# A change to a kernel

A Trainium2 kernel in raw Bass. Each change is traced through the code before it is run; then its result is given, and at the end why.

## The inputs

From the reference program:

~~~python
kernel_name = 'mk_adaln_ffn_d1_seqx_r8_919c57'
~~~

The reference program's inputs, by name, type and shape:

~~~text
x: float32 [16, 128, 128]
fside_Bx1x1024x16_0: float32 [16, 1, 128, 16]
cond_1024: float32 [16, 128]
L0_cond_W: float32 [128, 128]
L0_cond_fc_bias: float32 [128]
L0_ffn_gate_w: float32 [16, 128]
L0_ffn_up_w: float32 [16, 512, 128]
L0_ffn_up_b: float32 [16, 512]
L0_ffn_gw: float32 [16, 512, 128]
L0_ffn_gb: float32 [16, 512]
L0_ffn_down_w: float32 [16, 128, 512]
L0_ffn_down_b: float32 [16, 128]
L0_ffn_sh_gate_w: float32 [256, 128]
L0_ffn_sh_up_w: float32 [256, 128]
L0_ffn_sh_down_w: float32 [128, 256]
~~~

## The kernel

This version passes the check below.

~~~python
from contextlib import ExitStack
import concourse.bass as bass
from concourse import mybir
ALU = mybir.AluOpType
ACT = mybir.ActivationFunctionType
AX_X = mybir.AxisListType.X
F32 = mybir.dt.float32
BF16 = mybir.dt.bfloat16
I32 = mybir.dt.int32
P = 128
B = 16
T = B * P
R = 16
E = 16
CAP = T * 2 // E
CT = CAP // P
F = 512
FC = F // P
SH = 256
SC = SH // P
K = P // E
CH = T // K
HB = CH // P
ROW = P + E
UPPER = [4.0 ** (6 - n) for n in range(7)]
LOWER = [4.0 ** (7 - n) / 65536 for n in range(8)]
STEPS = len(UPPER) + len(LOWER)
C_WT, C_COND, C_FCB = 0, 128, 144
C_FIRST = C_FCB + 1
C_GATE, C_ID, C_J, C_UNIT = C_FIRST, C_FIRST + 240, C_FIRST + 368, C_FIRST + 369
C_NEXT = C_UNIT + 3 * STEPS
C_N = C_NEXT + 3 * STEPS
WARM = 8
SEARCHED = 7
GATE_AT = P - E
B_ONES, B_HALF, B_LOW, B_IOTA = 0, P, 2 * P, 3 * P
B_BLK = B_IOTA + P * B
B_N = B_BLK + E * B
S_G, S_U, S_D = 0, SH, 2 * SH
S_N = 3 * SH
G_G, G_U, G_GB, G_UB = 0, F, 2 * F, 2 * F + FC
G_N = 2 * F + 2 * FC
def moe_program(nc, xT, x, fsT, cf, cb, shw, wgu, wd, down_b, out):
    ctx = ExitStack()
    with ctx:
        def sb(name, shape, dt=F32):
            return ctx.enter_context(nc.sbuf_tensor(name, shape, dt))
        def sem(name):
            return ctx.enter_context(nc.semaphore(name))
        table = nc.dram_tensor("h_and_scores", (T, ROW), F32, kind="Internal").ap()
        xT_sb = sb("xT_sb", [P, B, P])
        x_sb = sb("x_sb", [P, B, P])
        fsT_sb = sb("fsT_sb", [R, B, P])
        cf_sb = sb("cf_sb", [P, C_N])
        cb_sb = sb("cb_sb", [P, B_N], BF16)
        sh_sb = sb("sh_sb", [P, S_N])
        db_sb = sb("db_sb", [P, E, P])
        wgu_sb = [sb(f"wgu{i}", [P, G_N]) for i in range(2)]
        wd_sb = [sb(f"wd{i}", [P, FC, P]) for i in range(2)]
        biasT = sb("biasT", [P, B])
        weff = sb("weff", [P, B, P])
        hT = sb("hT", [P, T])
        hrow = sb("hrow", [P, B, ROW])
        score = sb("score", [P, CH])
        cand = sb("cand", [P, 3])
        place = sb("place", [P, 1])
        place4 = sb("place4", [P, 1])
        passed = sb("passed", [P, 3])
        fine = sb("fine", [P, CH])
        signs = sb("signs", [P, CH])
        low_half = sb("low_half", [P, CH])
        hits = sb("hits", [P, 3, CH])
        cnt = sb("cnt", [P, 3], BF16)
        warm = sb("warm", [P, P], BF16)
        spare = sb("spare", [P, 2])
        rank_cnt = sb("rank_cnt", [P, 3], BF16)
        above = sb("above", [P, CH])
        equal = sb("equal", [P, CH])
        zeros = sb("zeros", [P, CH])
        ranks = sb("ranks", [P, 2, CH])
        slot = sb("slot", [P, CH])
        second = sb("second", [P, E, B])
        row_of = sb("row_of", [P, E, B], BF16)
        parts = sb("parts", [P, 2, E, B], BF16)
        sh_silu = sb("sh_silu", [P, SH])
        sh_up = sb("sh_up", [P, SH])
        sh_act = sb("sh_act", [P, SH])
        sh_y = sb("sh_y", [P, P])
        first = sb("first", [P, B, P])
        onehot = [sb(f"onehot{i}", [P, P, B], BF16) for i in range(2)]
        parts_of = [sb(f"parts_of{i}", [P, CT, 4, B], BF16) for i in range(2)]
        idx_all = sb("idx_all", [P, E, CT], I32)
        idx_g = [sb(f"idx_g{i}", [P, CT], I32) for i in range(2)]
        idx_s = [sb(f"idx_s{i}", [P, CT], I32) for i in range(2)]
        rows = [sb(f"rows{i}", [P, CT, ROW]) for i in range(2)]
        weight = sb("weight", [P, E, CT])
        xinT = [sb(f"xinT{i}", [P, CAP]) for i in range(2)]
        silu = sb("silu", [P, FC, CAP])
        act_sb = [sb(f"act{i}", [P, FC, CAP]) for i in range(2)]
        y_raw = sb("y_raw", [P, CT, P])
        y_sb = [sb(f"y{i}", [P, CT, P]) for i in range(2)]
        bank = [ctx.enter_context(nc.psum_tensor(f"bank{i}", [P, 512], F32)) for i in range(8)]
        WT = cf_sb[:, C_WT:C_WT + P]
        ident = cf_sb[:, C_ID:C_ID + P]
        token = cf_sb[:, C_J:C_J + 1]
        ones = cb_sb[:, B_ONES:B_ONES + P]
        half = cb_sb[:, B_HALF:B_HALF + P]
        halves = score[:].bitcast(mybir.dt.uint16).rearrange("p (c two) -> p c two", two=2)
        lower = cb_sb[:, B_LOW:B_LOW + P]
        iota = cb_sb[:, B_IOTA:B_IOTA + P * B].rearrange("p (m b) -> p m b", b=B)
        block_at = cb_sb[:, B_BLK:B_BLK + E * B].rearrange("p (e b) -> p e b", b=B)
        ld_fs, ld_wt, ld_cf, ld_cb, warm_ready = (
            sem("ld_fs"), sem("ld_wt"), sem("ld_cf"), sem("ld_cb"), sem("warm_ready"))
        ld_x = [sem(f"ld_x{g}") for g in range(4)]
        ld_sh, ld_xrow, ld_db = sem("ld_sh"), sem("ld_xrow"), sem("ld_db")
        ld_wgu = [sem(f"ld_wgu{i}") for i in range(2)]
        ld_wd = [sem(f"ld_wd{i}") for i in range(2)]
        bias_ready, lowrank_ready, weff_ready = sem("bias_ready"), sem("lowrank_ready"), sem("weff_ready")
        y_ready, h_ready, hrow_T, hrow_ready = sem("y_ready"), sem("h_ready"), sem("hrow_T"), sem("hrow_ready")
        logits_ready, score_ready, scoreT, hscore_ready = (
            sem("logits_ready"), sem("score_ready"), sem("scoreT"), sem("hscore_ready"))
        counted, counted_act, summed, cand_ready, fine_ready, low_ready = (
            sem("counted"), sem("counted_act"), sem("summed"), sem("cand_ready"), sem("fine_ready"), sem("low_ready"))
        sh_gu, sh_silu_ready, sh_up_ready, sh_act_ready, sh_down, sh_y_ready, first_ready = (
            sem("sh_gu"), sem("sh_silu_ready"), sem("sh_up_ready"), sem("sh_act_ready"), sem("sh_down"),
            sem("sh_y_ready"), sem("first_ready"))
        rank_counted, offs_ready, slot_ready, slotT, chain = (
            sem("rank_counted"), sem("offs_ready"), sem("slot_ready"), sem("slotT"), sem("chain"))
        parts_ready, pool_turn, second_ready = sem("parts_ready"), sem("pool_turn"), sem("second_ready")
        table_done = [sem(f"table_done{i}") for i in range(2)]
        first_done = [sem(f"first_done{i}") for i in range(2)]
        onehot_ready, idx_summed, idx_ready = sem("onehot_ready"), sem("idx_summed"), sem("idx_ready")
        gathered = [sem(f"gathered{i}") for i in range(2)]
        scattered = [sem(f"scattered{i}") for i in range(2)]
        xin_T, xin_ready = sem("xin_T"), sem("xin_ready")
        gu_ready, silu_ready, act_ready = sem("gu_ready"), sem("silu_ready"), sem("act_ready")
        down_ready, y_read, y_done = sem("down_ready"), sem("y_read"), sem("y_done")
        def loads(s, e):
            return e // 2 * s + s
        UNROLL = 4
        TURNS = (E - 4) // UNROLL
        block = ctx.enter_context(nc.Block())
        @block.sync
        def _(sp):
            sp.dma_start(fsT_sb[:], fsT).then_inc(ld_fs, 16)
            for g in range(4):
                sp.dma_start(xT_sb[:, 4 * g:4 * g + 4, :], xT[:, 4 * g:4 * g + 4, :]).then_inc(ld_x[g], 16)
            sp.dma_start(cf_sb[:, C_FIRST:], cf[:, C_FIRST:]).then_inc(ld_cf, 16)
            sp.dma_start(cb_sb[:], cb).then_inc(ld_cb, 16)
            sp.dma_start(sh_sb[:], shw).then_inc(ld_sh, 16)
            sp.dma_start(x_sb[:], x).then_inc(ld_xrow, 16)
            for e in range(2):
                sp.dma_start(wgu_sb[e][:], wgu[e]).then_inc(ld_wgu[e], 16)
                sp.dma_start(wd_sb[e][:], wd[e]).then_inc(ld_wd[e], 16)
            sp.dma_start(db_sb[:], down_b.partition_broadcast(P)).then_inc(ld_db, 16)
            sp.wait_ge(hrow_ready, 4)
            sp.wait_ge(hscore_ready, 1)
            trows = table.rearrange("(b p) c -> p b c", p=P)
            for n in range(2):
                sp.dma_start(trows[:, 8 * n:8 * n + 8, :], hrow[:, 8 * n:8 * n + 8, :]).then_inc(table_done[n], 16)
            orows = out.rearrange("b p c -> p b c")
            for n in range(2):
                sp.wait_ge(first_ready, 8 * n + 8)
                sp.dma_start(orows[:, 8 * n:8 * n + 8, :], first[:, 8 * n:8 * n + 8, :]).then_inc(first_done[n], 16)
            def load_gu(e, p):
                sp.wait_ge(act_ready, e * FC - FC)
                sp.dma_start(wgu_sb[p][:], wgu[bass.ds(e, 1)].rearrange("o p c -> (o p) c")).then_inc(ld_wgu[p], 16)
            def load_d(e, p):
                sp.wait_ge(down_ready, e - 1)
                sp.dma_start(wd_sb[p][:], wd[bass.ds(e, 1)].rearrange("o p c d -> (o p) c d")).then_inc(ld_wd[p], 16)
            with sp.Fori(0, (E - 2) // 2) as i:
                for u in range(2):
                    load_gu(i * 2 + (2 + u), u)
                    load_d(i * 2 + (2 + u), u)
            for s in scattered:
                sp.wait_ge(s, 16 * CT * E // 2)
        @block.tensor
        def _(pe):
            def keep_warm(n):
                for _ in range(n):
                    pe.matmul(bank[7][:, :], warm[:], warm[:, None, :].broadcast_to([P, 4, P]),
                              start=True, stop=True)
            pe.wait_ge(warm_ready, 1)
            keep_warm(WARM)
            def low_rank(g):
                for n in range(4):
                    f = fsT_sb[:, 4 * g + n, :]
                    mm = pe.matmul(bank[g][:, n * P:(n + 1) * P], f, f, start=True, stop=True)
                mm.then_inc(lowrank_ready, 1)
            def project(g):
                pe.wait_ge(weff_ready, g + 1)
                pe.wait_ge(ld_x[g], 16)
                for n in range(4):
                    mm = pe.matmul(bank[4 + g][:, n * P:(n + 1) * P], weff[:, 4 * g + n, :],
                                   xT_sb[:, 4 * g + n, :], start=True, stop=True)
                mm.then_inc(y_ready, 1)
            def logits(g):
                for k in range(g * 4 // HB, (g + 1) * 4 // HB):
                    pe.wait_ge(h_ready, max(HB * (k + 1), 4))
                    at = C_GATE + GATE_AT - E * k
                    mm = pe.matmul(bank[4][:, 0:CH], cf_sb[:, at:at + P], hT[:, k * CH:(k + 1) * CH],
                                   start=(k == 0), stop=(k == K - 1))
                if g == 3:
                    mm.then_inc(logits_ready, 1)
            def h_rows(g):
                for b in range(4 * g, 4 * g + 4):
                    tr = pe.transpose(bank[g][:, b % 4 * P:(b % 4 + 1) * P], hT[:, b * P:(b + 1) * P], ident)
                tr.then_inc(hrow_T, 1)
            pe.wait_ge(ld_fs, 16)
            low_rank(0)
            low_rank(1)
            project(0)
            low_rank(2)
            project(1)
            low_rank(3)
            project(2)
            pe.wait_ge(ld_cf, 16)
            logits(0)
            project(3)
            h_rows(0)
            for g in range(1, 4):
                logits(g)
                h_rows(g)
            def shared_in(t):
                if t:
                    pe.wait_ge(sh_up_ready, t)
                for c in range(2 * SC):
                    mm = pe.matmul(bank[1][:, c * P:(c + 1) * P], sh_sb[:, c * P:(c + 1) * P],
                                   hT[:, t * P:(t + 1) * P], start=True, stop=True)
                mm.then_inc(sh_gu, 1)
            def shared_out(t):
                pe.wait_ge(sh_act_ready, t + 1)
                if t:
                    pe.wait_ge(sh_y_ready, t)
                for c in range(SC):
                    mm = pe.matmul(bank[2][:, 0:P], sh_act[:, c * P:(c + 1) * P],
                                   sh_sb[:, S_D + c * P:S_D + (c + 1) * P], start=(c == 0), stop=(c == SC - 1))
                mm.then_inc(sh_down, 1)
            def sum_counts(n):
                pe.wait_ge(counted, n + 1)
                pe.matmul(bank[0][:, 0:2], ones, cnt[:, 0:2], start=True, stop=True)
                pe.wait_ge(counted_act, n + 1)
                pe.matmul(bank[0][:, 2:3], half, cnt[:, 2:3], start=True, stop=True).then_inc(summed, 1)
            pe.wait_ge(ld_cb, 16)
            pe.wait_ge(ld_sh, 16)
            pe.wait_ge(hrow_ready, 3)
            pe.wait_ge(score_ready, 1)
            for h in range(HB):
                tr = pe.transpose(bank[5][:, h * P:(h + 1) * P], score[:, h * P:(h + 1) * P], ident)
            tr.then_inc(scoreT, 1)
            for n in range(STEPS):
                sum_counts(n)
                if n < 2 * SEARCHED:
                    (shared_out if n % 2 else shared_in)(n // 2)
            blocks = iter(range(SEARCHED, B))
            def shared_next():
                t = next(blocks)
                shared_in(t)
                if t > SEARCHED:
                    shared_out(t - 1)
            shared_next()
            pe.wait_ge(rank_counted, 1)
            pe.matmul(bank[0][:, 8:10], lower, rank_cnt[:, 1:3], start=True, stop=False)
            pe.matmul(bank[0][:, 8:10], ones, rank_cnt[:, 0:2], start=False, stop=True).then_inc(offs_ready, 1)
            shared_next()
            pe.wait_ge(slot_ready, 1)
            for h in range(HB):
                tr = pe.transpose(bank[3][:, h * P:(h + 1) * P], slot[:, h * P:(h + 1) * P], ident)
            tr.then_inc(slotT, 1)
            shared_next()
            def sum_indices(e, p, ahead):
                pe.wait_ge(onehot_ready, e + 1)
                if ahead:
                    pe.wait_ge(idx_ready, e)
                for b in range(B):
                    mm = pe.matmul(bank[0][:, 0:4 * CT], onehot[p][:, :, b],
                                   parts_of[p][:, :, :, b].rearrange("p n q -> p (n q)"),
                                   start=(b == 0), stop=(b == B - 1))
                mm.then_inc(idx_summed, 1)
            def transpose_rows(e, p, ahead):
                pe.wait_ge(gathered[p], loads(16 * CT, e))
                if ahead:
                    pe.wait_ge(xin_ready, e)
                for c in range(CT):
                    tr = pe.transpose(bank[3][:, c * P:(c + 1) * P], rows[p][:, c, 0:P], ident)
                tr.then_inc(xin_T, 1)
            def gate_up(e, p, ahead):
                pe.wait_ge(xin_ready, e + 1)
                pe.wait_ge(ld_wgu[p], loads(16, e))
                for f in range(FC):
                    if ahead:
                        pe.wait_ge(act_ready, e * FC + (f + 1 - FC))
                    pe.matmul(bank[4 + f][:, 0:CAP], wgu_sb[p][:, G_G + f * P:G_G + (f + 1) * P], xinT[p][:],
                              start=True, stop=True)
                    pe.matmul(bank[4 + f][:, CAP:2 * CAP], wgu_sb[p][:, G_U + f * P:G_U + (f + 1) * P],
                              xinT[p][:], start=True, stop=True).then_inc(gu_ready, 1)
            def down(e, p, ahead):
                pe.wait_ge(act_ready, e * FC + FC)
                pe.wait_ge(ld_wd[p], loads(16, e))
                if ahead:
                    pe.wait_ge(y_read, e)
                for c in range(CT):
                    for f in range(FC):
                        mm = pe.matmul(bank[2][:, c * P:(c + 1) * P], act_sb[p][:, f, c * P:(c + 1) * P],
                                       wd_sb[p][:, f, :], start=(f == 0), stop=(f == FC - 1))
                mm.then_inc(down_ready, 1)
            def expert(e, p):
                transpose_rows(e + 1, 1 - p, True)
                gate_up(e, p, True)
                sum_indices(e + 3, 1 - p, True)
                down(e - 1, 1 - p, True)
            sum_indices(0, 0, False)
            shared_next()
            sum_indices(1, 1, True)
            shared_next()
            sum_indices(2, 0, True)
            shared_next()
            shared_next()
            transpose_rows(0, 0, False)
            shared_next()
            gate_up(0, 0, False)
            transpose_rows(1, 1, True)
            sum_indices(3, 1, True)
            shared_next()
            shared_out(B - 1)
            pe.wait_ge(sh_y_ready, B)
            with pe.Fori(0, TURNS) as i:
                for u in range(UNROLL):
                    expert(i * UNROLL + (1 + u), (1 + u) % 2)
            for e in range(E - 3, E):
                if e + 1 < E:
                    transpose_rows(e + 1, 1 - e % 2, True)
                gate_up(e, e % 2, True)
                down(e - 1, 1 - e % 2, True)
            down(E - 1, 1, True)
        @block.scalar
        def _(act):
            act.dma_start(cf_sb[:, 0:C_FIRST], cf[:, 0:C_FIRST]).then_inc(ld_wt, 16)
            act.wait_ge(warm_ready, 1)
            act.activation(spare[:, 0:1], warm[:, 0:1], ACT.Gelu)
            act.wait_ge(bias_ready, 1)
            for b in range(B):
                if b % 4 == 0:
                    act.wait_ge(y_ready, b // 4 + 1)
                act.activation(hT[:, b * P:(b + 1) * P], bank[4 + b // 4][:, b % 4 * P:(b % 4 + 1) * P],
                               ACT.Gelu, bias=biasT[:, b:b + 1]).then_inc(h_ready, 1)
            act.wait_ge(logits_ready, 1)
            act.activation(score[:], bank[4][:, 0:CH], ACT.Sigmoid).then_inc(score_ready, 1)
            act.wait_ge(score_ready, 1)
            def second_part():
                act.wait_ge(second_ready, 1)
                act.activation(parts[:, 0], second[:], ACT.Copy, scale=token).then_inc(parts_ready, 1)
            def count_third(n):
                act.wait_ge(cand_ready, n + 1)
                if n:
                    act.wait_ge(summed, n)
                if n == len(UPPER):
                    act.wait_ge(fine_ready, 1)
                with nc.allow_low_precision(reason="integers up to 256"):
                    act.activation(signs[:], halves[:, :, 1] if n < len(UPPER) else fine[:], ACT.Sign,
                                   bias=cand[:, 2:3], accum_out=cnt[:, 2:3]).then_inc(counted_act, 1)
            def shared_read(t):
                act.wait_ge(sh_gu, t + 1)
                if t:
                    act.wait_ge(sh_act_ready, t)
                act.activation(sh_silu[:], bank[1][:, 0:SH], ACT.Silu).then_inc(sh_silu_ready, 1)
                act.activation(sh_up[:], bank[1][:, SH:2 * SH], ACT.Copy).then_inc(sh_up_ready, 1)
            def shared_y(t):
                act.wait_ge(sh_down, t + 1)
                if t:
                    act.wait_ge(first_ready, t)
                act.activation(sh_y[:], bank[2][:, 0:P], ACT.Copy).then_inc(sh_y_ready, 1)
            count_third(0)
            act.activation(spare[:, 1:2], warm[:, 0:1], ACT.Silu)
            act.activation(low_half[:], halves[:, :, 0], ACT.Copy, scale=1.0 / 65536).then_inc(low_ready, 1)
            for n in range(1, STEPS):
                count_third(n)
                if n <= 2 * SEARCHED:
                    if n % 2:
                        shared_read(n // 2)
                    else:
                        shared_y(n // 2 - 1)
                if n == 1:
                    act.wait_ge(scoreT, 1)
                    act.activation(hrow[:, :, P:ROW].rearrange("p (k h) e -> p h k e", h=HB),
                                   bank[5][:, 0:CH].rearrange("p (h k e) -> p h k e", h=HB, k=K), ACT.Copy
                                   ).then_inc(hscore_ready, 1)
            blocks = iter(range(SEARCHED, B))
            def shared_next():
                t = next(blocks)
                shared_read(t)
                if t > SEARCHED:
                    shared_y(t - 1)
            shared_next()
            shared_next()
            second_part()
            for _ in range(5):
                shared_next()
            def read_rows(e, p, ahead):
                act.wait_ge(gathered[p], loads(16 * CT, e))
                act.activation(weight[:, bass.ds(e, 1), :].rearrange("p o c -> p (o c)"),
                               rows[p][:, :, bass.ds(P + e, 1)].rearrange("p c o -> p (c o)"), ACT.Copy)
                act.wait_ge(xin_T, e + 1)
                if ahead:
                    act.wait_ge(gu_ready, e * FC - FC)
                act.activation(xinT[p][:], bank[3][:, 0:CAP], ACT.Copy).then_inc(xin_ready, 1)
            def silus(e, p, ahead):
                for f in range(FC):
                    act.wait_ge(gu_ready, e * FC + (f + 1))
                    if ahead:
                        act.wait_ge(act_ready, e * FC + (f + 1 - FC))
                    act.activation(silu[:, f, :], bank[4 + f][:, 0:CAP], ACT.Silu,
                                   bias=wgu_sb[p][:, G_GB + f:G_GB + f + 1]).then_inc(silu_ready, 1)
            act.wait_ge(ld_wgu[0], 16)
            read_rows(0, 0, False)
            shared_next()
            silus(0, 0, False)
            read_rows(1, 1, False)
            shared_next()
            shared_y(B - 1)
            with act.Fori(0, TURNS) as i:
                for u in range(UNROLL):
                    e = i * UNROLL + (1 + u)
                    read_rows(e + 1, u % 2, True)
                    act.wait_ge(ld_wgu[1 - u % 2], loads(16, e))
                    silus(e, 1 - u % 2, True)
            for e in range(E - 3, E):
                if e + 1 < E:
                    read_rows(e + 1, (e + 1) % 2, True)
                act.wait_ge(ld_wgu[e % 2], loads(16, e))
                silus(e, e % 2, True)
        @block.gpsimd
        def _(pool):
            pool.wait_ge(ld_xrow, 16)
            def shared_mul(t, ahead):
                pool.wait_ge(sh_up_ready, t + 1)
                if ahead:
                    pool.wait_ge(sh_down, t)
                pool.tensor_tensor(sh_act[:], sh_silu[:], sh_up[:], ALU.mult).then_inc(sh_act_ready, 1)
            def add_x(t):
                pool.wait_ge(sh_y_ready, t + 1)
                pool.tensor_tensor(first[:, bass.ds(t, 1), :].rearrange("p o c -> p (o c)"), sh_y[:],
                                   x_sb[:, bass.ds(t, 1), :].rearrange("p o c -> p (o c)"), ALU.add
                                   ).then_inc(first_ready, 1)
            def shared_block(t):
                shared_mul(t, True)
                add_x(t - 1)
            shared_mul(0, False)
            with pool.Fori(1, SEARCHED + 2) as i:
                shared_block(i)
            pool.wait_ge(second_ready, 1)
            pool.wait_ge(ld_cb, 16)
            pool.tensor_tensor(parts[:, 1], second[:], block_at, ALU.mult).then_inc(parts_ready, 1)
            shared_block(SEARCHED + 2)
            def gather(e, p, ahead):
                pool.wait_ge(idx_ready, e + 1)
                if ahead:
                    pool.wait_ge(xin_ready, e - 1)
                pool.sem_inc(pool_turn, 1)
                for c in range(CT):
                    pool.indirect_dma_start(rows[p][:, c, :], None, table,
                                            bass.IndirectOffsetOnAxis(ap=idx_g[p][:, c:c + 1], axis=0)
                                            ).then_inc(gathered[p], 16)
            def scatter(e, p):
                pool.wait_ge(y_done, e + 1)
                pool.wait_ge(scattered[1 - p], (e + 1) // 2 * (16 * CT))
                pool.sem_inc(pool_turn, 1)
                for c in range(CT):
                    pool.indirect_dma_start(out.rearrange("b p c -> (b p) c"),
                                            bass.IndirectOffsetOnAxis(ap=idx_s[p][:, c:c + 1], axis=0),
                                            y_sb[p][:, c, :], None, compute_op=ALU.add
                                            ).then_inc(scattered[p], 16)
            for n in range(2):
                pool.wait_ge(table_done[n], 16)
            gather(0, 0, False)
            shared_block(SEARCHED + 3)
            gather(1, 1, False)
            with pool.Fori(SEARCHED + 4, B - 1) as i:
                shared_block(i)
            gather(2, 0, True)
            shared_block(B - 1)
            add_x(B - 1)
            gather(3, 1, True)
            for n in range(2):
                pool.wait_ge(first_done[n], 16)
            with pool.Fori(0, TURNS) as i:
                for u in range(UNROLL):
                    gather(i * UNROLL + (4 + u), u % 2, True)
                    scatter(i * UNROLL + u, u % 2)
            for e in range(E - 4, E):
                scatter(e, e % 2)
        @block.vector
        def _(dve):
            linked = [0]
            def link(ins):
                linked[0] += 1
                ins.then_inc(chain, 1)
                dve.wait_ge(chain, linked[0])
            dve.memset(warm[:], 0.0).then_inc(warm_ready, 1)
            dve.memset(zeros[:], 0.0)
            dve.memset(rank_cnt[:], 0.0)
            dve.wait_ge(ld_wt, 16)
            dve.tensor_scalar(biasT[:], cf_sb[:, C_COND:C_COND + B], cf_sb[:, C_FCB:C_FCB + 1], None, ALU.add
                              ).then_inc(bias_ready, 1)
            for g in range(4):
                dve.wait_ge(lowrank_ready, g + 1)
                dve.scalar_tensor_tensor(weff[:, 4 * g:4 * g + 4, :],
                                         bank[g][:, :].rearrange("p (b o) -> p b o", b=4), 1.0 / (P * R),
                                         WT[:, None, :].broadcast_to([P, 4, P]), ALU.mult, ALU.add
                                         ).then_inc(weff_ready, 1)
            for g in range(4):
                dve.wait_ge(hrow_T, g + 1)
                dve.tensor_copy(hrow[:, 4 * g:4 * g + 4, 0:P], bank[g][:, :].rearrange("p (b o) -> p b o", b=4)
                                ).then_inc(hrow_ready, 1)
            dve.wait_ge(ld_cf, 16)
            link(dve.tensor_copy(cand[:], cf_sb[:, C_NEXT:C_NEXT + 3]))
            dve.engine_nop().then_inc(cand_ready, 1)
            dve.wait_ge(ld_cb, 16)
            for p in range(2):
                dve.tensor_scalar(parts_of[p][:, 0, 0, :], block_at[:, 0, :], 0.0, token, ALU.mult, ALU.add)
                dve.tensor_copy(parts_of[p][:, 0, 1, :], block_at[:, 0, :])
                link(dve.memset(parts_of[p][:, 1, 0:2, :], 0.0))
            dve.wait_ge(score_ready, 1)
            for n in range(STEPS):
                upper = n < len(UPPER)
                data = halves[:, :, 1] if upper else fine[:]
                first_step = n in (0, len(UPPER))
                last_step = n in (len(UPPER) - 1, STEPS - 1)
                for j in range(2):
                    c = dve.tensor_scalar(hits[:, j, :], data, cand[:, j:j + 1], -CH / 2, ALU.is_ge, ALU.add,
                                          accum_out=cnt[:, j:j + 1])
                c.then_inc(counted, 1)
                if not first_step:
                    link(dve.tensor_scalar(place4[:], place[:], 4.0, None, ALU.mult))
                dve.wait_ge(summed, n + 1)
                link(dve.tensor_scalar(passed[:], bank[0][:, 0:3], float(CAP - T // 2),
                                       0.0 if first_step else place4[:], ALU.is_ge, ALU.add,
                                       accum_out=place[:]))
                if not last_step:
                    unit = C_UNIT + 3 * n
                    nxt = C_NEXT + 3 * (n + 1)
                    dve.scalar_tensor_tensor(cand[:], cf_sb[:, unit:unit + 3], place[:],
                                             cf_sb[:, nxt:nxt + 3], ALU.mult, ALU.add).then_inc(cand_ready, 1)
                    dve.wait_ge(cand_ready, n + 2)
                elif upper:
                    dve.wait_ge(low_ready, 1)
                    dve.scalar_tensor_tensor(fine[:], halves[:, :, 1], place[:], low_half[:], ALU.subtract,
                                             ALU.add).then_inc(fine_ready, 1)
                    nxt = C_NEXT + 3 * (n + 1)
                    dve.tensor_copy(cand[:], cf_sb[:, nxt:nxt + 3]).then_inc(cand_ready, 1)
                    dve.wait_ge(cand_ready, n + 2)
            link(dve.tensor_scalar(place4[:], place[:], LOWER[-1], None, ALU.mult))
            dve.tensor_scalar(above[:], fine[:], place4[:], None, ALU.is_gt)
            link(dve.tensor_scalar(equal[:], fine[:], place4[:], None, ALU.is_equal))
            dve.tensor_tensor_scan(ranks[:, 0, :], above[:], zeros[:], 0.0, ALU.add, ALU.add)
            link(dve.tensor_tensor_scan(ranks[:, 1, :], equal[:], zeros[:], 0.0, ALU.add, ALU.add))
            dve.tensor_copy(rank_cnt[:, 1:3], ranks[:, :, CH - 1]).then_inc(rank_counted, 1)
            dve.wait_ge(offs_ready, 1)
            dve.scalar_tensor_tensor(above[:], ranks[:, 0, :], bank[0][:, 8:9], above[:], ALU.add, ALU.mult)
            link(dve.scalar_tensor_tensor(equal[:], ranks[:, 1, :], bank[0][:, 9:10], equal[:], ALU.add, ALU.mult))
            dve.tensor_tensor(slot[:], above[:], equal[:], ALU.add).then_inc(slot_ready, 1)
            dve.wait_ge(slotT, 1)
            at = bank[3][:, 0:CH].rearrange("p (b e) -> p e b", e=E)
            dve.tensor_scalar(second[:], at, float(P), None, ALU.is_gt).then_inc(second_ready, 1)
            dve.wait_ge(second_ready, 1)
            link(dve.scalar_tensor_tensor(row_of[:], second[:], -float(P), at, ALU.mult, ALU.add))
            def one_hot(e, p, ahead):
                if ahead:
                    dve.wait_ge(idx_summed, e - 1)
                of = parts[:, :, bass.ds(e, 1), :].rearrange("p q o b -> p (q o) b")
                dve.tensor_copy(parts_of[p][:, 1, 2:4, :], of)
                dve.tensor_scalar(parts_of[p][:, 0, 2:4, :], of, -1.0, None, ALU.mult)
                dve.tensor_tensor(onehot[p][:], iota, row_of[:, bass.ds(e, 1), :].broadcast_to([P, P, B]),
                                  ALU.is_equal).then_inc(onehot_ready, 1)
            def indices(e, p, ahead):
                dve.wait_ge(idx_summed, e + 1)
                if ahead:
                    dve.wait_ge(gathered[p], loads(16 * CT, e - 2))
                pair = bank[0][:, 0:4 * CT].rearrange("p (n q) -> p n q", q=4)
                with nc.allow_low_precision(reason="token numbers"):
                    dve.tensor_reduce(idx_all[:, bass.ds(e, 1), :].rearrange("p o c -> p (o c)"), pair, AX_X,
                                      ALU.add)
                    dve.tensor_reduce(idx_g[p][:], pair, AX_X, ALU.add).then_inc(idx_ready, 1)
            def gated(e, p, ahead):
                if ahead:
                    dve.wait_ge(down_ready, e - 1)
                for f in range(FC):
                    dve.wait_ge(silu_ready, e * FC + (f + 1))
                    dve.scalar_tensor_tensor(act_sb[p][:, f, :], bank[4 + f][:, CAP:2 * CAP],
                                             wgu_sb[p][:, G_UB + f:G_UB + f + 1], silu[:, f, :],
                                             ALU.add, ALU.mult).then_inc(act_ready, 1)
            def weighted(e, p):
                dve.wait_ge(down_ready, e + 1)
                dve.wait_ge(y_done, e)
                dve.tensor_tensor(y_raw[:], bank[2][:, 0:CT * P].rearrange("p (c d) -> p c d", c=CT),
                                  db_sb[:, bass.ds(e, 1), :].broadcast_to([P, CT, P]), ALU.add
                                  ).then_inc(y_read, 1)
                dve.wait_ge(scattered[p], e // 2 * (16 * CT))
                dve.tensor_copy(idx_s[p][:], idx_all[:, bass.ds(e, 1), :].rearrange("p o c -> p (o c)"))
                dve.wait_ge(y_read, e + 1)
                for c in range(CT):
                    last = dve.tensor_scalar(y_sb[p][:, c, :], y_raw[:, c, :],
                                             weight[:, bass.ds(e, 1), c], None, ALU.mult)
                last.then_inc(y_done, 1)
            dve.wait_ge(parts_ready, 2)
            one_hot(0, 0, False)
            indices(0, 0, False)
            one_hot(1, 1, False)
            one_hot(2, 0, True)
            indices(1, 1, False)
            dve.wait_ge(ld_db, 16)
            dve.wait_ge(ld_wgu[0], 16)
            one_hot(3, 1, True)
            indices(2, 0, True)
            gated(0, 0, False)
            indices(3, 1, True)
            with dve.Fori(0, TURNS) as i:
                for u in range(UNROLL):
                    e = i * UNROLL + (1 + u)
                    p = (1 + u) % 2
                    one_hot(e + 3, 1 - p, True)
                    dve.wait_ge(ld_wgu[p], loads(16, e))
                    gated(e, p, True)
                    indices(e + 3, 1 - p, True)
                    weighted(e - 1, 1 - p)
            for e in range(E - 3, E):
                dve.wait_ge(ld_wgu[e % 2], loads(16, e))
                gated(e, e % 2, True)
                weighted(e - 1, 1 - e % 2)
            weighted(E - 1, 1)
def kernel(x, fside_Bx1x1024x16_0, cond_1024, L0_cond_W, L0_cond_fc_bias, L0_ffn_gate_w, L0_ffn_up_w, L0_ffn_up_b,
           L0_ffn_gw, L0_ffn_gb, L0_ffn_down_w, L0_ffn_down_b, L0_ffn_sh_gate_w, L0_ffn_sh_up_w, L0_ffn_sh_down_w):
    import ml_dtypes
    import numpy as np
    import concourse.bacc as bacc
    from concourse.bass_utils import run_bass_kernel_spmd
    f32 = np.float32
    p = np.arange(P)
    cf = np.zeros((P, C_N), f32)
    cf[:, C_WT:C_WT + P] = np.transpose(L0_cond_W)
    cf[:, C_COND:C_COND + B] = np.transpose(cond_1024)
    cf[:, C_FCB] = L0_cond_fc_bias
    cf[:, C_GATE + GATE_AT:C_GATE + GATE_AT + E] = np.transpose(L0_ffn_gate_w)
    cf[:, C_ID:C_ID + P] = np.eye(P)
    cf[:, C_J] = p
    for n in range(STEPS):
        unit = (UPPER + LOWER)[n]
        half = 0.5 if n < len(UPPER) else 0.5 / 65536
        cf[:, C_UNIT + 3 * n:C_UNIT + 3 * n + 3] = unit, unit, -unit
        cf[:, C_NEXT + 3 * n:C_NEXT + 3 * n + 3] = unit, 2 * unit, half - 3 * unit
    cb = np.zeros((P, B_N), f32)
    same = p[:, None] % E == p[None, :] % E
    cb[:, B_ONES:B_ONES + P] = same
    cb[:, B_HALF:B_HALF + P] = 0.5 * same
    cb[:, B_LOW:B_LOW + P] = same & (p[:, None] // E < p[None, :] // E)
    cb[:, B_IOTA:B_IOTA + P * B] = np.repeat(p + 1, B)
    cb[:, B_BLK:B_BLK + E * B] = np.tile((P * np.arange(B)).reshape(K, HB).T.ravel(), E)
    cb = cb.astype(ml_dtypes.bfloat16)
    def down_layout(w):
        h = w.shape[-1]
        v = np.swapaxes(np.asarray(w), -1, -2)
        v = v.reshape(v.shape[:-2] + (h // P, P, P))
        return np.ascontiguousarray(np.moveaxis(v, -3, -2))
    def bias_layout(v):
        return np.moveaxis(np.asarray(v).reshape(E, FC, P), 1, 2)
    arrays = {
        "xT": np.ascontiguousarray(np.transpose(x, (2, 0, 1))),
        "x": np.ascontiguousarray(np.transpose(x, (1, 0, 2))),
        "fsT": np.ascontiguousarray(np.transpose(np.asarray(fside_Bx1x1024x16_0)[:, 0], (2, 0, 1))),
        "cf": cf,
        "cb": cb,
        "shw": np.concatenate([np.transpose(L0_ffn_sh_gate_w), np.transpose(L0_ffn_sh_up_w),
                               down_layout(L0_ffn_sh_down_w).reshape(P, SH)], axis=1),
        "wgu": np.concatenate([np.swapaxes(np.asarray(L0_ffn_gw), 1, 2), np.swapaxes(np.asarray(L0_ffn_up_w), 1, 2),
                               bias_layout(L0_ffn_gb), bias_layout(L0_ffn_up_b)], axis=2),
        "wd": down_layout(L0_ffn_down_w),
        "down_b": np.ascontiguousarray(L0_ffn_down_b),
    }
    nc = bacc.Bacc("TRN2", target_bir_lowering=False, num_devices=1)
    args = [nc.dram_tensor(f"in_{n}", a.shape, mybir.dt.from_np(a.dtype), kind="ExternalInput").ap()
            for n, a in arrays.items()]
    out = nc.dram_tensor("out_0", (B, P, P), F32, kind="ExternalOutput").ap()
    moe_program(nc, *args, out)
    r = run_bass_kernel_spmd(nc, [{f"in_{n}": a for n, a in arrays.items()}], core_ids=[0])
    return r.results[0]["out_0"]
~~~

## The check

Each version is built for the chip and then run in the instruction-level simulator with its race detector on. The run must end, and the outputs must be finite and agree with the reference within bounds. A version can fail by a data race, a semaphore race, a deadlock, NaN or inf, wrong values, a read of memory that it has not written, or a refusal by the build. The simulator fills memory that was never written with NaN and refuses most reads of bytes that still belong to an earlier tile.

## Change 1, to the kernel above

~~~diff
--- before.py
+++ after.py
@@ -31,7 +31,8 @@
 C_NEXT = C_UNIT + 3 * STEPS
 C_N = C_NEXT + 3 * STEPS
 WARM = 8
-SEARCHED = 7
+IN_STEPS, OUT_STEPS = range(0, STEPS, 2), range(3, STEPS, 2)
+SLOTS = B - len(OUT_STEPS)
 GATE_AT = P - E
 B_ONES, B_HALF, B_LOW, B_IOTA = 0, P, 2 * P, 3 * P
 B_BLK = B_IOTA + P * B
@@ -40,7 +41,7 @@
 S_N = 3 * SH
 G_G, G_U, G_GB, G_UB = 0, F, 2 * F, 2 * F + FC
 G_N = 2 * F + 2 * FC
-def moe_program(nc, xT, x, fsT, cf, cb, shw, wgu, wd, down_b, out):
+def moe_program(nc, xT, fsT, cf, cb, shw, wgu, wd, down_b, out):
     ctx = ExitStack()
     with ctx:
         def sb(name, shape, dt=F32):
@@ -49,7 +50,6 @@
             return ctx.enter_context(nc.semaphore(name))
         table = nc.dram_tensor("h_and_scores", (T, ROW), F32, kind="Internal").ap()
         xT_sb = sb("xT_sb", [P, B, P])
-        x_sb = sb("x_sb", [P, B, P])
         fsT_sb = sb("fsT_sb", [R, B, P])
         cf_sb = sb("cf_sb", [P, C_N])
         cb_sb = sb("cb_sb", [P, B_N], BF16)
@@ -66,6 +66,7 @@
         place = sb("place", [P, 1])
         place4 = sb("place4", [P, 1])
         passed = sb("passed", [P, 3])
+        coarse = sb("coarse", [P, CH])
         fine = sb("fine", [P, CH])
         signs = sb("signs", [P, CH])
         low_half = sb("low_half", [P, CH])
@@ -82,10 +83,9 @@
         second = sb("second", [P, E, B])
         row_of = sb("row_of", [P, E, B], BF16)
         parts = sb("parts", [P, 2, E, B], BF16)
-        sh_silu = sb("sh_silu", [P, SH])
-        sh_up = sb("sh_up", [P, SH])
-        sh_act = sb("sh_act", [P, SH])
-        sh_y = sb("sh_y", [P, P])
+        sh_silu = [sb(f"sh_silu{i}", [P, SH]) for i in range(2)]
+        sh_up = [sb(f"sh_up{i}", [P, SH]) for i in range(2)]
+        sh_act = [sb(f"sh_act{i}", [P, SH]) for i in range(2)]
         first = sb("first", [P, B, P])
         onehot = [sb(f"onehot{i}", [P, P, B], BF16) for i in range(2)]
         parts_of = [sb(f"parts_of{i}", [P, CT, 4, B], BF16) for i in range(2)]
@@ -112,18 +112,18 @@
         ld_fs, ld_wt, ld_cf, ld_cb, warm_ready = (
             sem("ld_fs"), sem("ld_wt"), sem("ld_cf"), sem("ld_cb"), sem("warm_ready"))
         ld_x = [sem(f"ld_x{g}") for g in range(4)]
-        ld_sh, ld_xrow, ld_db = sem("ld_sh"), sem("ld_xrow"), sem("ld_db")
+        ld_sh, ld_db = sem("ld_sh"), sem("ld_db")
         ld_wgu = [sem(f"ld_wgu{i}") for i in range(2)]
         ld_wd = [sem(f"ld_wd{i}") for i in range(2)]
         bias_ready, lowrank_ready, weff_ready = sem("bias_ready"), sem("lowrank_ready"), sem("weff_ready")
         y_ready, h_ready, hrow_T, hrow_ready = sem("y_ready"), sem("h_ready"), sem("hrow_T"), sem("hrow_ready")
         logits_ready, score_ready, scoreT, hscore_ready = (
             sem("logits_ready"), sem("score_ready"), sem("scoreT"), sem("hscore_ready"))
-        counted, counted_act, summed, cand_ready, fine_ready, low_ready = (
-            sem("counted"), sem("counted_act"), sem("summed"), sem("cand_ready"), sem("fine_ready"), sem("low_ready"))
-        sh_gu, sh_silu_ready, sh_up_ready, sh_act_ready, sh_down, sh_y_ready, first_ready = (
-            sem("sh_gu"), sem("sh_silu_ready"), sem("sh_up_ready"), sem("sh_act_ready"), sem("sh_down"),
-            sem("sh_y_ready"), sem("first_ready"))
+        counted, counted_act, summed, cand_ready, fine_ready, low_ready, coarse_ready = (
+            sem("counted"), sem("counted_act"), sem("summed"), sem("cand_ready"), sem("fine_ready"), sem("low_ready"),
+            sem("coarse_ready"))
+        sh_gu, sh_up_ready, sh_act_ready, sh_down, first_ready = (
+            sem("sh_gu"), sem("sh_up_ready"), sem("sh_act_ready"), sem("sh_down"), sem("first_ready"))
         rank_counted, offs_ready, slot_ready, slotT, chain = (
             sem("rank_counted"), sem("offs_ready"), sem("slot_ready"), sem("slotT"), sem("chain"))
         parts_ready, pool_turn, second_ready = sem("parts_ready"), sem("pool_turn"), sem("second_ready")
@@ -139,6 +139,17 @@
             return e // 2 * s + s
         UNROLL = 4
         TURNS = (E - 4) // UNROLL
+        sh_bank = [bank[1], bank[7]]
+        def shared_behind(n, finish, start):
+            if n in OUT_STEPS:
+                finish(OUT_STEPS.index(n))
+            if n in IN_STEPS:
+                start(IN_STEPS.index(n))
+        def shared_slot(n, finish, start):
+            if len(OUT_STEPS) + n < B:
+                finish(len(OUT_STEPS) + n)
+            if len(IN_STEPS) + n < B:
+                start(len(IN_STEPS) + n)
         block = ctx.enter_context(nc.Block())
         @block.sync
         def _(sp):
@@ -148,7 +159,6 @@
             sp.dma_start(cf_sb[:, C_FIRST:], cf[:, C_FIRST:]).then_inc(ld_cf, 16)
             sp.dma_start(cb_sb[:], cb).then_inc(ld_cb, 16)
             sp.dma_start(sh_sb[:], shw).then_inc(ld_sh, 16)
-            sp.dma_start(x_sb[:], x).then_inc(ld_xrow, 16)
             for e in range(2):
                 sp.dma_start(wgu_sb[e][:], wgu[e]).then_inc(ld_wgu[e], 16)
                 sp.dma_start(wd_sb[e][:], wd[e]).then_inc(ld_wd[e], 16)
@@ -222,19 +232,20 @@
                 logits(g)
                 h_rows(g)
             def shared_in(t):
-                if t:
-                    pe.wait_ge(sh_up_ready, t)
+                if t > 1:
+                    pe.wait_ge(sh_up_ready, t - 1)
                 for c in range(2 * SC):
-                    mm = pe.matmul(bank[1][:, c * P:(c + 1) * P], sh_sb[:, c * P:(c + 1) * P],
+                    mm = pe.matmul(sh_bank[t % 2][:, c * P:(c + 1) * P], sh_sb[:, c * P:(c + 1) * P],
                                    hT[:, t * P:(t + 1) * P], start=True, stop=True)
                 mm.then_inc(sh_gu, 1)
             def shared_out(t):
+                if t:
+                    pe.wait_ge(first_ready, t)
+                pe.matmul(bank[2][:, 0:P], xT_sb[:, t, :], ident, start=True, stop=False)
                 pe.wait_ge(sh_act_ready, t + 1)
-                if t:
-                    pe.wait_ge(sh_y_ready, t)
                 for c in range(SC):
-                    mm = pe.matmul(bank[2][:, 0:P], sh_act[:, c * P:(c + 1) * P],
-                                   sh_sb[:, S_D + c * P:S_D + (c + 1) * P], start=(c == 0), stop=(c == SC - 1))
+                    mm = pe.matmul(bank[2][:, 0:P], sh_act[t % 2][:, c * P:(c + 1) * P],
+                                   sh_sb[:, S_D + c * P:S_D + (c + 1) * P], start=False, stop=(c == SC - 1))
                 mm.then_inc(sh_down, 1)
             def sum_counts(n):
                 pe.wait_ge(counted, n + 1)
@@ -250,14 +261,10 @@
             tr.then_inc(scoreT, 1)
             for n in range(STEPS):
                 sum_counts(n)
-                if n < 2 * SEARCHED:
-                    (shared_out if n % 2 else shared_in)(n // 2)
-            blocks = iter(range(SEARCHED, B))
+                shared_behind(n, shared_out, shared_in)
+            slot_n = iter(range(SLOTS))
             def shared_next():
-                t = next(blocks)
-                shared_in(t)
-                if t > SEARCHED:
-                    shared_out(t - 1)
+                shared_slot(next(slot_n), shared_out, shared_in)
             shared_next()
             pe.wait_ge(rank_counted, 1)
             pe.matmul(bank[0][:, 8:10], lower, rank_cnt[:, 1:3], start=True, stop=False)
@@ -267,6 +274,7 @@
             for h in range(HB):
                 tr = pe.transpose(bank[3][:, h * P:(h + 1) * P], slot[:, h * P:(h + 1) * P], ident)
             tr.then_inc(slotT, 1)
+            shared_next()
             shared_next()
             def sum_indices(e, p, ahead):
                 pe.wait_ge(onehot_ready, e + 1)
@@ -314,16 +322,14 @@
             sum_indices(1, 1, True)
             shared_next()
             sum_indices(2, 0, True)
-            shared_next()
-            shared_next()
+            for n in slot_n:
+                shared_slot(n, shared_out, shared_in)
             transpose_rows(0, 0, False)
-            shared_next()
+            pe.wait_ge(sh_up_ready, B)
             gate_up(0, 0, False)
             transpose_rows(1, 1, True)
             sum_indices(3, 1, True)
-            shared_next()
-            shared_out(B - 1)
-            pe.wait_ge(sh_y_ready, B)
+            pe.wait_ge(first_ready, B)
             with pe.Fori(0, TURNS) as i:
                 for u in range(UNROLL):
                     expert(i * UNROLL + (1 + u), (1 + u) % 2)
@@ -354,48 +360,40 @@
                 act.wait_ge(cand_ready, n + 1)
                 if n:
                     act.wait_ge(summed, n)
+                if n == 1:
+                    act.wait_ge(coarse_ready, 1)
                 if n == len(UPPER):
                     act.wait_ge(fine_ready, 1)
                 with nc.allow_low_precision(reason="integers up to 256"):
-                    act.activation(signs[:], halves[:, :, 1] if n < len(UPPER) else fine[:], ACT.Sign,
+                    data = (coarse[:] if n else halves[:, :, 1]) if n < len(UPPER) else fine[:]
+                    act.activation(signs[:], data, ACT.Sign,
                                    bias=cand[:, 2:3], accum_out=cnt[:, 2:3]).then_inc(counted_act, 1)
             def shared_read(t):
                 act.wait_ge(sh_gu, t + 1)
-                if t:
-                    act.wait_ge(sh_act_ready, t)
-                act.activation(sh_silu[:], bank[1][:, 0:SH], ACT.Silu).then_inc(sh_silu_ready, 1)
-                act.activation(sh_up[:], bank[1][:, SH:2 * SH], ACT.Copy).then_inc(sh_up_ready, 1)
+                if t > 1:
+                    act.wait_ge(sh_act_ready, t - 1)
+                act.activation(sh_silu[t % 2][:], sh_bank[t % 2][:, 0:SH], ACT.Silu)
+                act.activation(sh_up[t % 2][:], sh_bank[t % 2][:, SH:2 * SH], ACT.Copy).then_inc(sh_up_ready, 1)
             def shared_y(t):
                 act.wait_ge(sh_down, t + 1)
-                if t:
-                    act.wait_ge(first_ready, t)
-                act.activation(sh_y[:], bank[2][:, 0:P], ACT.Copy).then_inc(sh_y_ready, 1)
+                act.activation(first[:, t, :], bank[2][:, 0:P], ACT.Copy).then_inc(first_ready, 1)
             count_third(0)
+            act.activation(coarse[:], halves[:, :, 1], ACT.Copy).then_inc(coarse_ready, 1)
             act.activation(spare[:, 1:2], warm[:, 0:1], ACT.Silu)
             act.activation(low_half[:], halves[:, :, 0], ACT.Copy, scale=1.0 / 65536).then_inc(low_ready, 1)
             for n in range(1, STEPS):
                 count_third(n)
-                if n <= 2 * SEARCHED:
-                    if n % 2:
-                        shared_read(n // 2)
-                    else:
-                        shared_y(n // 2 - 1)
+                shared_behind(n - 1, shared_y, shared_read)
                 if n == 1:
                     act.wait_ge(scoreT, 1)
                     act.activation(hrow[:, :, P:ROW].rearrange("p (k h) e -> p h k e", h=HB),
                                    bank[5][:, 0:CH].rearrange("p (h k e) -> p h k e", h=HB, k=K), ACT.Copy
                                    ).then_inc(hscore_ready, 1)
-            blocks = iter(range(SEARCHED, B))
-            def shared_next():
-                t = next(blocks)
-                shared_read(t)
-                if t > SEARCHED:
-                    shared_y(t - 1)
-            shared_next()
-            shared_next()
-            second_part()
-            for _ in range(5):
-                shared_next()
+            shared_behind(STEPS - 1, shared_y, shared_read)
+            for n in range(SLOTS):
+                if n == 2:
+                    second_part()
+                shared_slot(n, shared_y, shared_read)
             def read_rows(e, p, ahead):
                 act.wait_ge(gathered[p], loads(16 * CT, e))
                 act.activation(weight[:, bass.ds(e, 1), :].rearrange("p o c -> p (o c)"),
@@ -413,11 +411,8 @@
                                    bias=wgu_sb[p][:, G_GB + f:G_GB + f + 1]).then_inc(silu_ready, 1)
             act.wait_ge(ld_wgu[0], 16)
             read_rows(0, 0, False)
-            shared_next()
             silus(0, 0, False)
             read_rows(1, 1, False)
-            shared_next()
-            shared_y(B - 1)
             with act.Fori(0, TURNS) as i:
                 for u in range(UNROLL):
                     e = i * UNROLL + (1 + u)
@@ -431,27 +426,21 @@
                 silus(e, e % 2, True)
         @block.gpsimd
         def _(pool):
-            pool.wait_ge(ld_xrow, 16)
-            def shared_mul(t, ahead):
+            def shared_mul(t, p, ahead):
                 pool.wait_ge(sh_up_ready, t + 1)
                 if ahead:
-                    pool.wait_ge(sh_down, t)
-                pool.tensor_tensor(sh_act[:], sh_silu[:], sh_up[:], ALU.mult).then_inc(sh_act_ready, 1)
-            def add_x(t):
-                pool.wait_ge(sh_y_ready, t + 1)
-                pool.tensor_tensor(first[:, bass.ds(t, 1), :].rearrange("p o c -> p (o c)"), sh_y[:],
-                                   x_sb[:, bass.ds(t, 1), :].rearrange("p o c -> p (o c)"), ALU.add
-                                   ).then_inc(first_ready, 1)
-            def shared_block(t):
-                shared_mul(t, True)
-                add_x(t - 1)
-            shared_mul(0, False)
-            with pool.Fori(1, SEARCHED + 2) as i:
-                shared_block(i)
+                    pool.wait_ge(sh_down, t - 1)
+                pool.tensor_tensor(sh_act[p][:], sh_silu[p][:], sh_up[p][:], ALU.mult).then_inc(sh_act_ready, 1)
+            for t in range(2):
+                shared_mul(t, t, False)
+            with pool.Fori(1, 5) as i:
+                for u in range(2):
+                    shared_mul(i * 2 + u, u, True)
             pool.wait_ge(second_ready, 1)
             pool.wait_ge(ld_cb, 16)
             pool.tensor_tensor(parts[:, 1], second[:], block_at, ALU.mult).then_inc(parts_ready, 1)
-            shared_block(SEARCHED + 2)
+            for t in range(10, 12):
+                shared_mul(t, t % 2, True)
             def gather(e, p, ahead):
                 pool.wait_ge(idx_ready, e + 1)
                 if ahead:
@@ -473,13 +462,12 @@
             for n in range(2):
                 pool.wait_ge(table_done[n], 16)
             gather(0, 0, False)
-            shared_block(SEARCHED + 3)
+            shared_mul(12, 0, True)
             gather(1, 1, False)
-            with pool.Fori(SEARCHED + 4, B - 1) as i:
-                shared_block(i)
+            shared_mul(13, 1, True)
+            shared_mul(14, 0, True)
+            shared_mul(15, 1, True)
             gather(2, 0, True)
-            shared_block(B - 1)
-            add_x(B - 1)
             gather(3, 1, True)
             for n in range(2):
                 pool.wait_ge(first_done[n], 16)
@@ -523,9 +511,11 @@
             dve.wait_ge(score_ready, 1)
             for n in range(STEPS):
                 upper = n < len(UPPER)
-                data = halves[:, :, 1] if upper else fine[:]
+                data = (coarse[:] if n else halves[:, :, 1]) if upper else fine[:]
                 first_step = n in (0, len(UPPER))
                 last_step = n in (len(UPPER) - 1, STEPS - 1)
+                if n == 1:
+                    dve.wait_ge(coarse_ready, 1)
                 for j in range(2):
                     c = dve.tensor_scalar(hits[:, j, :], data, cand[:, j:j + 1], -CH / 2, ALU.is_ge, ALU.add,
                                           accum_out=cnt[:, j:j + 1])
@@ -544,7 +534,7 @@
                     dve.wait_ge(cand_ready, n + 2)
                 elif upper:
                     dve.wait_ge(low_ready, 1)
-                    dve.scalar_tensor_tensor(fine[:], halves[:, :, 1], place[:], low_half[:], ALU.subtract,
+                    dve.scalar_tensor_tensor(fine[:], coarse[:], place[:], low_half[:], ALU.subtract,
                                              ALU.add).then_inc(fine_ready, 1)
                     nxt = C_NEXT + 3 * (n + 1)
                     dve.tensor_copy(cand[:], cf_sb[:, nxt:nxt + 3]).then_inc(cand_ready, 1)
@@ -665,7 +655,6 @@
         return np.moveaxis(np.asarray(v).reshape(E, FC, P), 1, 2)
     arrays = {
         "xT": np.ascontiguousarray(np.transpose(x, (2, 0, 1))),
-        "x": np.ascontiguousarray(np.transpose(x, (1, 0, 2))),
         "fsT": np.ascontiguousarray(np.transpose(np.asarray(fside_Bx1x1024x16_0)[:, 0], (2, 0, 1))),
         "cf": cf,
         "cb": cb,
~~~

### Trace

1. The diff, hunk by hunk.
 - Constants: `IN_STEPS = range(0, 15, 2)` (8 entries), `OUT_STEPS = range(3, 15, 2)` (6), `SLOTS = 10`.
 - Signature and arrays: `x` and `x_sb` go, with `ld_xrow`.
 - Buffers: `coarse` is new; `sh_silu`, `sh_up`, `sh_act` become pairs; `sh_y` goes.
 - Semaphores: `coarse_ready` is new; `sh_silu_ready`, `sh_y_ready` go.
 - `sh_bank = [bank[1], bank[7]]`, with `shared_behind` and `shared_slot`.
 - PE: `shared_in` alternates banks; `shared_out` opens its group with an x matmul; slots are rearranged; two closing waits change.
 - ACT: `coarse` is written, `shared_y` writes `first`, and the schedule lags one step.
 - Pool: only the products remain, with fixed parities.
 - DVE: steps 1 to 6 and `fine` read `coarse`.

2. Names and arguments. `arrays` without `"x"` yields xT, fsT, cf, cb, shw, wgu, wd, down_b, which matches the new signature. `ld_xrow`, `sh_y_ready` and `sh_silu_ready` have no remaining user: Pool's first wait, `pe.wait_ge(sh_y_ready, B)` and the old `add_x` are all removed. Space shrinks: 8 KiB of `x_sb` leaves, while about 4 KiB arrives.

3. Coverage. Behind the steps, PE starts t=0..7 at n=0,2,..,14 and finishes t=0..5 at n=3,5,..,13. Slot n finishes 6+n and starts 8+n while those are below 16: slot 0 has 6 and 8, slot 7 has 13 and 15, slots 8 and 9 have only 14 and 15. PE consumes slot 0, slot 1, then 2 and 3 after `slotT`, 4 after `sum_indices(0)`, 5 after `sum_indices(1)`, and 6 to 9 in the `for`. ACT runs `range(10)`. Pool covers 0, 1, then i=1..4 gives 2..9, then 10, 11, 12, 13, 14, 15. All three cover 16 blocks in order.

4. Does the x matmul give x? `pe.matmul(bank[2][:, 0:P], xT_sb[:, t, :], ident, start=True, stop=False)` computes lhsT.T @ rhs, as the Trainium skill's page on TensorE states. xT_sb is [channel, block, token], so the result is [token, channel], which is the layout of `first`. The two down matmuls follow with start=False on the same columns. The PSUM page says the first flag clears bits over the whole bank and quadrants; between it and the last down matmul no other PE write falls in bank 2, so all 128 columns accumulate. Both operands are loaded: PE passed `ld_x[0..3]` in `project` and `ld_cf` before `logits(0)`.

5. Bank 2 reuse. The x matmul for t is issued ahead of the `sh_act_ready` wait. Could it hit ACT's read of t-1? `pe.wait_ge(first_ready, t)` stands before it, and `first_ready` is now incremented by the ACT copy that reads bank 2. For t=0 the earlier reader is DVE's `hrow` copy of g=2, covered by `hrow_ready` 3. The last read, t=15, precedes `down(0)` through `pe.wait_ge(first_ready, B)`; gate_up(0), transpose_rows(1) and sum_indices(3) use banks 4 to 7, 3 and 0.

6. Bank 7. `shared_in(1)` at n=2 writes it. Earlier users are the warm-up matmuls, `project(3)`, and ACT's Gelu reads of blocks 12 to 15. `logits(3)` waits `h_ready` up to HB*8 = 16, so those reads are complete. For t=3, `sh_up_ready >= 2` means block 1 was read. At the end `gate_up(0)` writes bank 7 at f=3; `pe.wait_ge(sh_up_ready, B)` covers the reads of block 15 there and block 14 in bank 1.

7. The paired SBUF buffers. ACT writing pair t%2 waits `sh_act_ready >= t-1`, so product t-2 has finished reading. Pool writing `sh_act[p]` waits `sh_down >= t-1`, so down matmul t-2 has finished. PE reads after `sh_act_ready >= t+1`. In the loop i=1, u=0 is t=2: waits 3 and 1; i=4, u=1 is t=9: waits 10 and 8. Parity u equals t%2.
 Pool waits only the Copy's `sh_up_ready`, while Silu precedes it without an increment. ScalarE is strict FIFO per the TensorE page, and Pool's old code also took `sh_up_ready` alone for both operands. The old semaphore on Silu had no waiter, so the cross-engine edge is the very one the running version used. The change adds no new assumption.

8. Deadlock within the steps. PE at n=3 waits `sh_act_ready` 1: Pool product 0 needs ACT `shared_read(0)`, issued after `count_third(1)`, already past. At n=5 finish(1) needs `first_ready` 1: `shared_y(0)` is behind index 3, after `count_third(4)`; `sum_counts(5)` already demanded `count_third(5)`. Start(2) at n=4 needs `sh_up_ready` 1, met. ACT after `count_third(5)` needs `sh_gu` 3, which PE posts after `sum_counts(4)`. At n=13 finish(5) needs `first_ready` 5: `shared_y(4)` is behind 11, after `count_third(12)`. No cycle.

9. Deadlock across slots. Slot 0: finish 6 needs `first_ready` 6 (ACT behind 13) and product 6; start 8 needs `sh_up_ready` 7. ACT's `shared_read(7)` after the steps needs `sh_gu` 8 from n=14. Slot 1: finish 7 needs `first_ready` 7 from ACT slot 0. Then `slotT` leads DVE to `second_ready`, which frees ACT's `second_part` before its slot 2 and Pool after product 9.
 Product 9 needs `sh_up_ready` 10 (ACT slot 1) and `sh_down` 8 (PE slot 1). PE slots 2 and 3 need products 8 and 9, both ahead of Pool's `second_ready` wait, so no circle forms. Product 11 needs read 11, fed by start 11 in PE slot 3, and `sh_down` 10 from the same slot. `sum_indices(0)` needs `parts_ready` 2, both posted by then.

10. Last slots against the gathers. `gather(0)` waits `idx_ready` 1 from `indices(0)`; product 12 follows and serves PE slot 6. `gather(1)` needs `idx_ready` 2, fed by PE `sum_indices(1)`, before slot 5; product 13 serves slot 7. Products 14 and 15 need `sh_down` 13 and 14, slots 6 and 7. Pool then reaches `gather(2)`, waiting `xin_ready` 1: ACT has finished slot 9 and runs `read_rows(0)`, which needs `gathered[0]` 32 and PE's `transpose_rows(0)`. Neither needs gather 2. Closed.

11. `coarse`. ACT copies `halves[:, :, 1]` (uint16, exact in fp32) after `count_third(0)`, with `score_ready` already waited. ACT waits `coarse_ready` at n=1 for its own read; DVE waits at n=1 before the two comparisons; the later `fine` read follows in DVE order. It is never rewritten. Values at every comparison equal the former uint16 conversions. The copy needs nothing from DVE step 1, so no cycle arises.

12. `first`. ACT writes [P, 128] per block; SP waits `first_ready` 8 and 16 before storing and Pool waits both `first_done` before scattering. Removing Pool's adds removes only that writer. `rows[0]` reuse still rests on `xin_ready`, and `idx_g` on `gathered`.

13. Weighing. No fault was met. The riskiest new access is the use of bank 7 for odd blocks next to `gate_up(0)`, closed by `pe.wait_ge(sh_up_ready, B)`; next is the early x matmul into bank 2, closed by `pe.wait_ge(first_ready, t)`. The forecast is that the run ends with matching values.

Verdict before the run: it passes the check (chance of passing: 90 in 100).

### Result

The version passed the check.

## Why change 1 passed

A near version deadlocked:

~~~text
DeadlockException: Deadlock detected!
simulate(): machine quiescent with 22 timeline(s) still parked — deadlock:
  Core 0: PL waits for ACT, ACT waits for PE, PE waits for PL.
  The program has branches, so an instruction said to be still to come may never run.
  Core 0: PL is stuck at I-1487 (EventSemaphore, just before kernel.py:450): xin_ready (Sem158) is 0 and must be >= 1. ACT I-1103 (Activation, kernel.py:404) wou
~~~

From that version to this one:

~~~diff
--- before.py
+++ after.py
@@ -467,6 +467,6 @@
             shared_mul(13, 1, True)
             shared_mul(14, 0, True)
+            shared_mul(15, 1, True)
             gather(2, 0, True)
-            shared_mul(15, 1, True)
             gather(3, 1, True)
             for n in range(2):
~~~

The fragile place is the end of the shared products in Pool's queue. `gather(2, 0, True)` waits `xin_ready` >= 1, which ACT's `read_rows(0, 0, False)` increments. ACT issues that only after all ten `shared_slot` turns, and turn 9 holds `shared_y(15)`, which waits `sh_down` >= 16. PE posts the sixteenth `sh_down` in `shared_out(15)`, which waits `sh_act_ready` >= 16, and Pool's `shared_mul(15, 1, True)` supplies the last increment. That line stands before `gather(2, 0, True)`, so the chain ends in work Pool has already issued. Product 15 itself needs only `sh_up_ready` 16 and `sh_down` 14, both fed by PE turn 7.

The near version placed the product after the gather. Its message reports the ring: PL waits for ACT, ACT for PE, PE for PL, with Pool stuck where `xin_ready` is 0 and must be >= 1. The ACT entry is cut off; by the code, ACT is likely in `shared_y(15)` and PE in `shared_out(15)`.

In the kernel before the change, ACT ran `read_rows(0, 0, False)` ahead of its last two shared blocks, so `gather(2, 0, True)` could safely precede `shared_block(B - 1)`. The change moved all shared blocks before that read. The rule comes from the code: an engine's queue must not wait on something that depends on its own later instruction.

The trace in hindsight. The forecast was right. Step 10 decided it: it put products 14 and 15 before `gather(2)` and ACT's turn 9 before `read_rows(0)`. It did not say that the order of the product and the gather is what opens the ring, and step 13 ranked bank 7 and bank 2 as riskier; the near run shows this order was a place of failure. The pass settles the deadlock questions of steps 8 to 10 and the values of steps 4 and 11 in the simulator. Step 7 closed Silu's missing increment partly on what the earlier version did. The Trainium skill's PSUM page gives ScalarE a strict FIFO queue; whether Silu's writes are visible once the later Copy completes is not settled for the chip by this run.

To carry over. When a change moves one engine's remaining shared work ahead of its first `read_rows`, check that every product that work needs is issued by Pool before the gather that waits on that read's semaphore.
